# A change to a kernel

A Trainium2 kernel in raw Bass. Each change is traced through the code before it is run; then its result is given, and at the end why.

## The inputs

From the reference program:

~~~python
kernel_name = 'mk_adj_preln_d2_adj_r2_aa3cb6'
~~~

The reference program's inputs, by name, type and shape:

~~~text
x: float32 [128, 128, 128]
adj: float32 [128, 128]
L0_gnn_W1: float32 [128, 128]
L0_gnn_b1: float32 [128]
L0_gnn_W2: float32 [128, 128]
L0_gnn_b2: float32 [128]
L1_gnn_Wg0: float32 [128, 128]
L1_gnn_bg0: float32 [128]
L1_gnn_Wg1: float32 [128, 128]
L1_gnn_bg1: float32 [128]
L1_gnn_Wih: float32 [4, 512, 128]
L1_gnn_Whh: float32 [4, 512, 128]
L1_gnn_bih: float32 [4, 512]
L1_gnn_bhh: float32 [4, 512]
~~~

## The kernel

This version passes the check below. Parts that the changes do not touch are left out, as marked.

~~~python
from contextlib import ExitStack
import concourse.bass as bass
from concourse import mybir
F32 = mybir.dt.float32
ALU = mybir.AluOpType
ACT = mybir.ActivationFunctionType
AX_X = mybir.AxisListType.X
N = 128
F = 16
LEAF = 16
LEVELS = 4
SPLITS = [[64], [32, 96], [16, 48, 80, 112]]
LANES = 2 * LEVELS
QR_SWEEPS = 16
DEFLATE = 8.0 * 2.0 ** -24
QR_EPS2 = (2.0 ** -24) ** 2
# ... lines 17 to 22 stand in the diff
STREAMS = 4
ROUNDS = BATCH // (GB * STREAMS)
GW = GB * D
SKIPS = 4
# ... lines 27 to 33 left out
class Tally:
    def __init__(self, sem, base=0):
        self.sem, self.base, self.n = sem, base, 0
# ... lines 37 to 40 left out
    def last(self, eng):
        eng.wait_ge(self.sem, self.base + self.n)
def build(nc, t_in, out):
    with ExitStack() as ctx:
        def sb(name, shape, dt=F32):
            return ctx.enter_context(nc.sbuf_tensor(name, shape, dt))
        def sem(name):
            return ctx.enter_context(nc.semaphore(name))
        banks = [ctx.enter_context(nc.psum_tensor(f"bank{i}", [128, 512], F32)) for i in range(8)]
        adj = sb("adj", [N, N])
        ident = sb("ident", [N, N + 1])
        ones = sb("ones", [N, N])
        below = sb("below", [N, N + 1])
        iota_f = sb("iota_f", [N, N])
        iota_p = sb("iota_p", [N, 1])
# ... lines 56 to 64 stand in the diff
        hB = sb("hB", [N, N])
        eB = sb("eB", [N, N])
        dB = sb("dB", [N, N])
        m = [sb(f"m{i}", [N, N]) for i in range(10)]
        PV = sb("PV", [N, 8 * GW])
        RC = sb("RC", [N, N * LANES])
        BIG = sb("BIG", [N, 8 * GW])
# ... lines 72 to 75 left out
        U = sb("U", [N, N])
# ... lines 77 to 85 left out
        X = sb("X", [N, BATCH, D])
# ... lines 87 to 93 left out
        bias = sb("bias", [N, 4 * SKIPS])
# ... lines 95 to 101 left out
        x_in = [sem(f"x_in{c}") for c in range(X_CHUNKS)]
        tables = sem("tables")
        weights_in = sem("weights_in")
# ... lines 105 to 111 stand in the diff
        ln_dev = sem("ln_dev")
        ln_done = sem("ln_done")
        eig_done = sem("eig_done")
        def per_stream(name):
            return [sem(f"{name}{i}") for i in range(STREAMS)]
        hid_ready, relu_ready = map(per_stream, ("hid", "relu"))
        out_ready, out_kept, back_ready, x1_ready = map(per_stream, ("o", "ok", "back", "x1"))
        h1_ready, mix_ready, mix_kept, lin_ready, lin_kept = map(per_stream, ("h1", "mix", "mixk", "lin", "link"))
        y_ready, z_ready, z_kept, conv_ready, H_ready = map(per_stream, ("y", "z", "zk", "conv", "H"))
        gates_ready, acts_ready, cell_part, cell_ready = map(per_stream, ("gates", "acts", "cellp", "cell"))
        tanh_ready, hidden_ready, turned_ready, sum_ready = map(per_stream, ("tanh", "hidden", "turned", "sum"))
# ... lines 123 to 130 left out
        consts = sem("consts")
        v_ = sem("v_")
        hv = sem("hv")
# ... lines 134 to 148 stand in the diff
        from_pe = sem("from_pe")
        rs_in = sem("rs_in")
        rs_out = sem("rs_out")
        st1, st2, tw = sem("st1"), sem("st2"), sem("tw")
        pool_s = sem("pool_s")
        pool_q = sem("pool_q")
        stv = sem("stv")
        q_in = sem("q_in")
        q_pe = sem("q_pe")
        q_act = sem("q_act")
# ... lines 159 to 175 stand in the diff
        d16, e16 = leaf[LP, 0:16], leaf[LP, 16:32]
        am = leaf[LP, 32:48]
        tmp = leaf[LP, 48:64]
        oh = leaf[LP, 64:80]
        runs = [leaf2[LP, 0:32], leaf2[LP, 32:64]]
        pick = leaf2[LP, 64:112].rearrange("p (c f) -> p c f", f=LEAF)
        sg = leaf[LP, 96:160]
        y16, span2, span4, span8, gam, neg16, prod, ratio, gain = (leaf3[LP, c * LEAF:(c + 1) * LEAF] for c in range(9))
        pair = leaf3[LP, 17 * LEAF:19 * LEAF].rearrange("p (b r c) -> p b r c", r=2, c=2)
        odd = leaf3[LP, 19 * LEAF:19 * LEAF + 8]
        four = leaf3[LP, 19 * LEAF + 8:19 * LEAF + 12].rearrange("p (r c) -> p r c", c=2)
        det, fresh, length, shrink, lift = (leaf3[LP, 11 * LEAF + c * (LEAF + 1):11 * LEAF + (c + 1) * (LEAF + 1)]
# ... lines 188 to 196 left out
        hT = [BIG[:, (6 + c) * GW:(7 + c) * GW] for c in range(2)]
        ring = [spare[:, (8 + c) * GW:(9 + c) * GW] for c in range(RING)]
        Q1, QH, QA, QU, QI, QV = (ahead[:, c * N:(c + 1) * N] for c in range(6))
# ... lines 200 to 222 left out
        def window(v, p, j, w0, nw):
            first = w0 * p + j
            return nodes(v)[:, first:first + (nw - 1) * p + 1:p, :]
        bank = [[banks[2 * i + c % 2][:] for c in range(4)] for i in range(STREAMS)]
# ... lines 227 to 234 left out
        def _(sp):
# ... lines 236 to 244 left out
            for t, name in ((b2B, "L0_gnn_b2"), (bg0B, "L1_gnn_bg0"), (bg1B, "L1_gnn_bg1")):
                sp.dma_start(t[:], t_in[name].rearrange("(a d) -> a d", a=1).to_broadcast([N, D])).then_inc(weights_in, 16)
# ... lines 247 to 260 left out
        def _(pool):
            p = Tally(consts)
            nc.gpsimd.memset(ones[:], 1.0).then_inc(pool_s, 1)
            pool.wait_ge(pool_s, 1)
            p.did(nc.gpsimd.affine_select(out=ident[:, 0:N], in_=ones[:], compare_op=ALU.is_equal, fill=0.0,
                                          base=0, pattern=[[-1, N]], channel_multiplier=1))
            p.did(nc.gpsimd.affine_select(out=below[:, 0:N], in_=ones[:], compare_op=ALU.is_gt, fill=0.0,
# ... lines 268 to 272 left out
            p.did(nc.gpsimd.iota(grid[:], pattern=[[1, F]], base=0, channel_multiplier=F,
                                 allow_small_or_imprecise_dtypes=True))
            p.did(nc.gpsimd.memset(leaf2[:], 1.0))
# ... lines 276 to 281 stand in the diff
            q = Tally(pool_q)
            def op(ins):
                q.did(ins)
                q.last(pool)
            op(nc.gpsimd.memset(S(NEG1, 2), -1.0))
            op(nc.gpsimd.memset(S(HALF, 2), 0.5))
            op(nc.gpsimd.memset(leaf3[LP, :], 1.0))
# ... lines 289 to 291 left out
            def go(ins):
                return q.did(ins)
# ... lines 294 to 402 left out
            nc.gpsimd.tensor_tensor(L(LFB), L(LF), L(LF + 1), ALU.subtract).then_inc(rs_out, 1)
# ... lines 404 to 406 left out
            nc.gpsimd.tensor_tensor(ln[:, 2, FIRST:BATCH], ln[:, 1, FIRST:BATCH],
                                    half[:].to_broadcast([N, BATCH - FIRST]), ALU.pow).then_inc(last_dev, 1)
        @block.scalar
        def _(act):
            act.wait_ge(rs_in, 1)
            nc.scalar.activation(sc[:, 6:7], sc[:, 4:5], ACT.Sqrt).then_inc(rs_out, 1)
            def x_statistics(b):
                total, lower, at = ln[:, 0, b:b + 1], ln[:, 3, b:b + 1], X[:, b, :]
                if b % (BATCH // X_CHUNKS) == 0:
                    act.wait_ge(x_in[b // (BATCH // X_CHUNKS)], 16)
                nc.scalar.activation(QP[0], at, ACT.Copy, accum_out=total).then_inc(stats_done, 1)
                act.wait_ge(stats_done, 3 * b + 1)
                nc.scalar.activation(lower, total, ACT.Copy, scale=-1.0 / D).then_inc(stats_done, 1)
# ... lines 420 to 439 stand in the diff
            nc.scalar.activation(ln[:, 2, :], ln[:, 1, :], ACT.Sqrt).then_inc(ln_dev, 1)
            copy = ACT.Copy
            act.wait_ge(q_pe, 1)
            nc.scalar.activation(QA, banks[3][:, 0:N], copy).then_inc(q_act, 1)
            act.wait_ge(q_pe, 2)
            nc.scalar.activation(QI, banks[6][:, 0:N], copy).then_inc(q_act, 1)
            act.wait_ge(q_pe, 3)
            nc.scalar.activation(QU, banks[4][:, 0:N], copy).then_inc(q_act, 1)
            act.wait_ge(q_pe, 4)
            nc.scalar.activation(h_neg[:], banks[5][:, 0:1], copy, scale=-1.0).then_inc(q_act, 1)
            for e in range(1, DOUBLINGS + 2):
                if e <= DOUBLINGS:
                    act.wait_ge(q_pe, squares_done(e))
# ... lines 453 to 455 left out
                if e > 1:
                    act.wait_ge(q_pe, sum_done(e - 1))
                    nc.scalar.activation(QI, banks[6][:, 0:N], copy).then_inc(q_act, 1)
            act.wait_ge(q_pe, sum_done(DOUBLINGS) + 1)
            act.wait_ge(q_act, 4)
            nc.scalar.activation(QV, banks[3][:, 0:N], copy, scale=h_neg[:]).then_inc(q_act, 1)
            act.wait_ge(q_pe, sum_done(DOUBLINGS) + 2)
            nc.scalar.activation(QT[:], banks[4][:, 0:N], copy).then_inc(q_act, 1)
            for c in range(2 * SKIPS):
                act.wait_ge(w_turned, c + 1)
                nc.scalar.activation(wT[:, c // SKIPS, c % SKIPS, :], banks[c % 2][:], ACT.Copy).then_inc(w_kept, 1)
            act.wait_ge(ln_done, 1)
            scale = sc[:, SCALE:SCALE + 1]
            nc.scalar.activation(pair_step[:, 1:, 1, 1, 0:LEVELS], EV[:, :, 1:N - 2:2].rearrange("p l b -> p b l"),
                                 ACT.Square, scale=scale).then_inc(ln_dev, 1)
            nc.scalar.activation(pair_step[:, 1:, 1, 1, LEVELS:LANES],
                                 EV[:, :, ::-1][:, :, 2:N:2].rearrange("p l b -> p b l"),
                                 ACT.Square, scale=scale).then_inc(ln_dev, 1)
            nc.scalar.activation(inner[:, :, 0:LEVELS], EV[:, :, 0:N:2].rearrange("p l b -> p b l"),
                                 ACT.Square, scale=scale).then_inc(ln_dev, 1)
            nc.scalar.activation(inner[:, :, LEVELS:LANES], EV[:, :, ::-1][:, :, 1:N:2].rearrange("p l b -> p b l"),
                                 ACT.Square, scale=scale).then_inc(ln_dev, 1)
            act.wait_ge(small_turned, 1)
            nc.scalar.activation(adjT[:], banks[0][:, 0:N], ACT.Copy).then_inc(w_kept, 1)
            nc.scalar.activation(bias[:], banks[0][:, N:N + 4 * SKIPS], ACT.Copy).then_inc(w_kept, 1)
            act.wait_ge(small_turned, 2)
            nc.scalar.activation(G0[:], banks[1][:, 0:N], ACT.Copy).then_inc(w_kept, 1)
            act.wait_ge(ln_done, 1)
            def turn_norm(g):
                for b in range(GB):
                    at = slice(g * GB + b, g * GB + b + 1)
                    ins = nc.scalar.activation(hs[g % STREAMS][:, b * D:(b + 1) * D], X[:, g * GB + b, :],
                                               ACT.Relu, bias=ln[:, 3, at], scale=ln[:, 2, at])
# ... lines 489 to 495 stand in the diff
                                     ACT.Copy).then_inc(first_kept, 1)
            for g in range(GROUPS + 2):
                if g < GROUPS:
# ... lines 499 to 504 left out
            nc.scalar.activation(sc[:, 24:28], sc[:, 20:24], ACT.Sqrt).then_inc(rs_out, 1)
            def batch(it, i, b):
                return it * (STREAMS * GB) + (i * GB + b)
            def normalize(it, i, b, done):
                at = bass.ds(batch(it, i, b), 1)
# ... lines 510 to 513 left out
            for it in range(ROUNDS):
                for i in range(STREAMS):
                    act.wait_ge(hid_ready[i], it + 1)
                    nc.scalar.activation(linS[i], bank[i][3 * it % 2], ACT.Relu, bias=b1[:, 0:1]).then_inc(relu_ready[i], 1)
                if it == ROUNDS - 2:
                    act.wait_ge(ln_var, 2)
                    nc.scalar.activation(ln[:, 2, 0:FIRST], ln[:, 1, 0:FIRST], ACT.Sqrt).then_inc(ln_dev, 1)
# ... lines 521 to 525 left out
            def gates(it, c, i, qs):
                p, j, _, nw = CELLS[c]
                T = GB * nw
                for q in qs:
                    if q == GATE_F and j == 0:
                        continue
                    at = (p - 1) * 4 + q
                    last = nc.scalar.activation(gate_out[q][i][:, 0:T], gate(i, q, T),
                                                ACT.Tanh if q == GATE_G else ACT.Sigmoid, bias=bias[:, at:at + 1])
                if q == GATE_F:
                    last.then_inc(acts_ready[i], 1)
            def cell_tanh(it, c, i):
                T = GB * CELLS[c][3]
# ... lines 539 to 567 left out
        B = [b[:, 0:N] for b in banks]
        M = [x[:] for x in m]
        @block.tensor
        def _(pe):
            n = [0]
            def mms(*jobs):
                n[0] += 1
                pe.wait_ge(to_pe, n[0])
                for j in jobs:
                    if len(j) == 2:
                        last = nc.tensor.transpose(j[0], j[1], ident[:, 0:N])
                    else:
                        last = nc.tensor.matmul(j[0], j[1], j[2], start=True, stop=True)
                last.then_inc(from_pe, 1)
            def keep_clock(n, spot):
# ... lines 583 to 602 stand in the diff
            pe.wait_ge(consts, 8)
            nc.tensor.matmul(banks[3][:, 0:1], adj[:], ones[:, 0:1], start=True, stop=True).then_inc(from_pe, 1)
            keep_clock(8, B[5])
            mms((B[4], ones[:], M[4]))
# ... lines 607 to 624 stand in the diff
                pe.wait_ge(q_act, powers_kept(e - 1) if e > 1 else 3)
                if e < DOUBLINGS:
                    nc.tensor.matmul(B[3], low, up, start=True, stop=True)
                if e <= DOUBLINGS:
                    nc.tensor.matmul(B[4], up, low, start=True, stop=True).then_inc(q_pe, 1)
                if e > 1:
                    pe.wait_ge(q_act, sum_kept(e - 2))
                    nc.tensor.matmul(B[6], low, QI, start=True, stop=False)
                    nc.tensor.matmul(B[6], ident[:, 0:N], QI, start=False, stop=True).then_inc(q_pe, 1)
            pe.wait_ge(q_act, sum_kept(DOUBLINGS))
            nc.tensor.matmul(B[3], QI, QU, start=True, stop=True).then_inc(q_pe, 1)
            pe.wait_ge(q_act, sum_kept(DOUBLINGS) + 1)
            nc.tensor.matmul(B[4], QU, QV, start=True, stop=False)
            nc.tensor.matmul(B[4], ident[:, 0:N], ident[:, 0:N], start=False, stop=True).then_inc(q_pe, 1)
            pe.wait_ge(weights_in, 16 * (2 * SKIPS + 10))
            for c in range(2 * SKIPS):
                if c >= 2:
                    pe.wait_ge(w_kept, c - 1)
                for q in range(4):
                    last = nc.tensor.transpose(banks[c % 2][:, q * D:(q + 1) * D], w_nat[:, c // SKIPS, c % SKIPS, q, :],
                                               ident[:, 0:N])
                last.then_inc(w_turned, 1)
            pe.wait_ge(w_kept, 2 * SKIPS)
            nc.tensor.transpose(banks[0][:, 0:N], adj[:], ident[:, 0:N])
            K = 4 * SKIPS
            nc.tensor.matmul(banks[0][:, N:N + K], bias_nat[:, 0, :], ident[0:K, 0:K], start=True, stop=False)
            nc.tensor.matmul(banks[0][:, N:N + K], bias_nat[:, 1, :], ident[0:K, 0:K],
                             start=False, stop=True).then_inc(small_turned, 1)
            pe.wait_ge(w_kept, 2 * SKIPS + 2)
            nc.tensor.matmul(banks[1][:, 0:N], bg0B[:], adjT[:], start=True, stop=True).then_inc(small_turned, 1)
# ... lines 655 to 667 stand in the diff
                    last = nc.tensor.matmul(banks[4 + g % 2][:, b * D:(b + 1) * D], hT[g % 2][:, b * D:(b + 1) * D], W1[:],
                                            start=True, stop=True)
                last.then_inc(first_ready, 1)
            for g in range(GROUPS + 1):
                if g == 7:
                    for c in range(2):
                        pe.wait_ge(stv, c + 1)
                        ins = nc.tensor.matmul(banks[6][:, 0:1], BIG[:, c * N:(c + 1) * N], ones[:, 0:1],
# ... lines 676 to 683 left out
            pe.wait_ge(first_kept, GROUPS)
            def also(*jobs):
                for j in jobs:
                    last = nc.tensor.matmul(j[0], j[1], j[2], start=True, stop=True)
                last.then_inc(from_pe, 1)
# ... lines 689 to 709 left out
            for it in range(ROUNDS):
                for i in range(STREAMS):
                    g = it * STREAMS + i
                    for b in range(GB):
                        last = nc.tensor.matmul(bank[i][3 * it % 2][:, b * N:(b + 1) * N], X[:, g * GB + b, :], U[:],
                                                start=True, stop=True)
                    last.then_inc(hid_ready[i], 1)
                for i in range(STREAMS):
# ... lines 718 to 720 left out
                    for b in range(GB):
                        last = nc.tensor.matmul(bank[i][(3 * it + 1) % 2][:, b * D:(b + 1) * D],
                                                linS[i][:, b * N:(b + 1) * N], W2[:], start=True, stop=True)
                    last.then_inc(out_ready[i], 1)
# ... lines 725 to 729 left out
            def mix(it, i, later):
# ... lines 731 to 733 left out
                for b in range(GB):
                    last = nc.tensor.matmul(bank[i][0][:, b * N:(b + 1) * N], hs[i][:, b * D:(b + 1) * D], adjT[:],
                                            start=True, stop=True)
                last.then_inc(mix_ready[i], 1)
            def turn_back(it, i):
                pe.wait_ge(hidden_ready[i], it * len(CELLS) + len(CELLS))
                for b in range(GB):
                    last = nc.tensor.transpose(bank[i][1][:, b * D:(b + 1) * D], nodes(HS[i])[:, :, b],
                                               ident[:, 0:N])
                last.then_inc(turned_ready[i], 1)
# ... lines 744 to 746 left out
            def zed(it, i):
                pe.wait_ge(y_ready[i], it + 1)
                for b in range(GB):
                    last = nc.tensor.matmul(bank[i][3][:, b * D:(b + 1) * D], yS[i][:, b * N:(b + 1) * N], Wg1[:],
                                            start=True, stop=True)
                last.then_inc(z_ready[i], 1)
            def conv(it, i):
                pe.wait_ge(z_kept[i], it + 1)
                for b in range(GB):
                    last = nc.tensor.matmul(bank[i][0][:, b * N:(b + 1) * N], zS[i][:, b * D:(b + 1) * D], adjT[:],
                                            start=True, stop=True)
                last.then_inc(conv_ready[i], 1)
            def cell(it, c, i):
                p, j, w0, nw = CELLS[c]
                T = GB * nw
# ... lines 762 to 770 left out
                for q in early:
                    last = nc.tensor.matmul(gate(i, q, T), wT[:, 0, p - 1, q * D:(q + 1) * D], xt,
                                            start=True, stop=(j == 0))
                if j:
                    pe.wait_ge(hidden_ready[i], it * len(CELLS) + c)
                    for q in early:
                        last = nc.tensor.matmul(gate(i, q, T), wT[:, 1, p - 1, q * D:(q + 1) * D],
                                                hS[i][:, 0:T], start=False, stop=True)
                for q in todo:
                    if q in early:
                        continue
                    last = nc.tensor.matmul(gate(i, q, T), wT[:, 0, p - 1, q * D:(q + 1) * D], xt,
                                            start=True, stop=(j == 0))
                    if j:
                        last = nc.tensor.matmul(gate(i, q, T), wT[:, 1, p - 1, q * D:(q + 1) * D],
                                                hS[i][:, 0:T], start=False, stop=True)
                last.then_inc(gates_ready[i], 1)
# ... lines 788 to 807 left out
        def _(dve):
# ... lines 809 to 811 left out
            def op(ins):
                t.did(ins)
                t.last(dve)
            def ask(ins):
                ins.then_inc(to_pe, 1)
                asked[0] += 1
                answered[0] += 1
                dve.wait_ge(from_pe, answered[0])
            def S(i, n=1):
                return sc[:, i:i + n]
            def total(dst, a, b, alu=ALU.add, junk=None):
                op(V.tensor_tensor_reduce(out=(m[9][:] if junk is None else junk), in0=a, in1=b, scale=1.0, scalar=0.0,
# ... lines 824 to 832 stand in the diff
            op(V.tensor_reduce(S(1), adj[:], AX_X, ALU.add))
            total(S(2), adj[:], I)
            op(V.tensor_tensor(S(3), S(1), S(2), ALU.subtract))
# ... lines 836 to 839 left out
            V.tensor_scalar(S(4), S(3), TINY, None, ALU.max).then_inc(rs_in, 1)
            t.did(V.scalar_tensor_tensor(out=M[5], in0=I, scalar=S(3), in1=adj[:], op0=ALU.mult, op1=ALU.subtract))
            dve.wait_ge(rs_in, 1)
            dve.wait_ge(rs_out, 1)
            op(V.reciprocal(S(6), S(6)))
            op(V.tensor_tensor(S(7), S(6), S(6), ALU.mult))
            op(V.tensor_tensor(S(7), S(7), S(4), ALU.mult))
            op(V.tensor_scalar(S(7), S(7), -0.5, 1.5, ALU.mult, ALU.add))
            op(V.tensor_scalar(S(7), S(7), S(6), S(5), ALU.mult, ALU.mult))
            ask(V.tensor_scalar(M[4], I, S(7), None, ALU.mult))
# ... lines 850 to 943 stand in the diff
                ins.then_inc(to_pe, 1)
                asked[0] += 1
                answered[0] += 1
                return answered[0]
            def also():
                answered[0] += 1
                return answered[0]
            def hear(answer):
# ... lines 952 to 961 stand in the diff
                mean, var, off = ln[:, 0, r], ln[:, 1, r], ln[:, 3, r]
                op(V.tensor_tensor(mean, st[:, 1, :], st[:, 4, :], ALU.subtract))
# ... lines 964 to 968 left out
            def inverse(r):
                mean, var, inv, off = (ln[:, c, r] for c in range(4))
                op(V.reciprocal(inv, inv))
# ... lines 972 to 980 left out
            n_e = go(V.scalar_tensor_tensor(out=M[0], in0=eB[:], scalar=-1.0, in1=eB[:], op0=ALU.mult, op1=ALU.max))
            n_E = go(V.tensor_copy(EV[:], eB[:].unsqueeze(1).to_broadcast([N, LEVELS, N])))
            dve.wait_ge(v_, n_dB)
            n_D = go(V.tensor_copy(D4[:], dB[:].unsqueeze(1).to_broadcast([N, LEVELS, N])))
            dve.wait_ge(v_, n_e)
# ... lines 986 to 996 left out
            n_h = go(V.tensor_reduce(S(HI), M[4], AX_X, ALU.max))
# ... lines 998 to 1005 left out
            dve.wait_ge(v_, n_h)
            n_h = go(V.tensor_scalar(S(H1), S(HI), S(LO), 1.001 / (N * F), ALU.subtract, ALU.mult))
            dve.wait_ge(v_, n_h)
            n_sc = go(V.tensor_scalar(S(SCALE), S(H1), N * F / (8 * 1.001), 1e-12, ALU.mult, ALU.max))
            for l in range(LEVELS - 1):
# ... lines 1011 to 1013 left out
                n_s = go(V.tensor_scalar(wrow[:, l, right], eB[:, left], 0.0, -2.0, ALU.is_ge, ALU.mult))
                go(V.tensor_scalar(wrow[:, 3 + l, left], M[0][:, left], 2.0 ** 0.5, None, ALU.mult))
                go(V.tensor_scalar(wrow[:, 3 + l, right], M[0][:, left], 2.0 ** 0.5, None, ALU.mult))
                if l == 0:
                    dve.wait_ge(v_, n_h)
                    n_h = go(V.scalar_tensor_tensor(out=S(LO), in0=S(H1), scalar=-0.5, in1=S(LO),
# ... lines 1020 to 1022 left out
                dve.wait_ge(v_, n_s)
# ... lines 1024 to 1052 left out
            def sturm(sem):
                op(V.tensor_scalar(XS, XG[:], S(SCALE), None, ALU.mult))
                points = XS.unsqueeze(1).to_broadcast([N, PAIRS // 2, F])
                for half_of, one in ((UPPER, 0), (LOWER, 1)):
                    go(V.tensor_tensor(det[:, half_of, 0, :], DS2[:, half_of, 1 - one:2 - one].to_broadcast([N, PAIRS // 2, F]),
                                       points, ALU.subtract))
                    n_a = go(V.tensor_tensor(step_of[:, half_of, 1, 0, :],
                                             DS2[:, half_of, one:one + 1].to_broadcast([N, PAIRS // 2, F]),
                                             points, ALU.subtract))
                dve.wait_ge(v_, n_a)
                n_a = go(V.tensor_tensor(step_of[:, :, 0, 0, :], det[:, :, 0, :], step_of[:, :, 1, 0, :], ALU.mult))
                go(V.tensor_tensor(step_of[:, :, 0, 1, :], det[:, :, 0, :], step_of[:, :, 1, 1, :], ALU.mult))
                dve.wait_ge(v_, n_a)
# ... lines 1066 to 1127 left out
            for f in range(2, F):
                c = f % 2
                dve.wait_ge(v_, n_b[c])
                ins = V.scalar_tensor_tensor(out=below_j[c], in0=iota_f[:], scalar=cnt[:, f:f + 1], in1=below_j[c],
# ... lines 1132 to 1150 left out
            STRETCH = PAIRS // 8
# ... lines 1152 to 1163 left out
            def twisted(sem):
# ... lines 1165 to 1168 left out
                for lanes, rows in ((slice(0, LEVELS), D4[:]), (slice(LEVELS, LANES), D4[:, :, ::-1])):
                    go(V.tensor_scalar(pair_step[:, :, 1, 0, lanes], rows[:, :, 0:N:2].rearrange("p l b -> p b l"),
                                       S(SCALE), S(LAMS), ALU.mult, ALU.subtract))
                    n_s = go(V.tensor_scalar(second[:, :, lanes], rows[:, :, 1:N:2].rearrange("p l b -> p b l"),
                                             S(SCALE), S(LAMS), ALU.mult, ALU.subtract))
                dve.wait_ge(v_, n_s)
                n_s = go(V.tensor_tensor(pair_step[:, :, 0, 0, :], second, pair_step[:, :, 1, 0, :], ALU.mult))
                go(V.tensor_tensor(pair_step[:, 1:, 0, 1, :], second[:, 1:, :], pair_step[:, 1:, 1, 1, :], ALU.mult))
                dve.wait_ge(v_, n_s)
# ... lines 1178 to 1183 left out
                for b in range(1, PAIRS):
                    dve.wait_ge(sem, told)
                    before = minor[:, b - 1, :, :]
                    if b % STRETCH == 0:
                        k, live = b // STRETCH, split_at[2 * b] + 1
# ... lines 1189 to 1195 left out
                        before = entry[:, k]
# ... lines 1197 to 1214 left out
                n_e = go(V.reciprocal(over_entry, entry[:, :, 0, :]))
# ... lines 1216 to 1219 left out
                dve.wait_ge(v_, n_e)
# ... lines 1221 to 1223 left out
                n_r = go(V.tensor_tensor(ratio[:, ::STRETCH, 0, :], entry[:, :, 0, :], over[:, ::STRETCH, 1, :], ALU.mult))
# ... lines 1225 to 1418 left out
            def cell(it, c, i):
                p, j, _, nw = CELLS[c]
                T = GB * nw
# ... lines 1422 to 1430 left out
            def hidden(it, c, i):
                p, j, w0, nw = CELLS[c]
                T = GB * nw
# ... lines 1434 to 1509 left out
~~~

## The check

Each version is built for the chip and then run in the instruction-level simulator with its race detector on. The run must end, and the outputs must be finite and agree with the reference within bounds. A version can fail by a data race, a semaphore race, a deadlock, NaN or inf, wrong values, a read of memory that it has not written, or a refusal by the build. The simulator fills memory that was never written with NaN and refuses most reads of bytes that still belong to an earlier tile. The race detector takes semaphore waits and drains, with what follows from them, as order. Queue order serves between TensorE's matmuls and transposes, except in the row-tile case below; on another engine it does not order a compute instruction's write after an earlier compute instruction's read, whatever the distance. It also counts as data races, when nothing orders them, two engines on one PSUM bank and 32-partition quadrant, reads included; two matmuls from different row tiles of one tiling mode into one bank and quadrant; and two Pool instructions in which different Q7 cores both read or both write the same 16 partitions, the cores being counted from each operand's start partition. A wait on an engine's compute instruction covers its earlier compute instructions. Most reads of SBUF or PSUM bytes last written under another tensor's name are refused, padding included.

## Change 1, to the kernel above

~~~diff
--- before.py
+++ after.py
@@ -17,6 +17,8 @@
 TINY = 1e-30
 REGULAR = 1e-12
 REFINES = 3
+NUDGE = 1e-10
+FLOOR = 1e-26
 HELD = 4
 BATCH, D = 128, 128
 GB = 4
@@ -56,9 +58,12 @@
         grid = sb("grid", [N, F])
         Lap = sb("Lap", [N, N])
         A = sb("A", [N, N])
-        uB = sb("uB", [N, 2, N])
-        UC = sb("UC", [N, N, 3])
-        Um = UC[:, :, 2]
+        rowsB = sb("rowsB", [N, 3 * N])
+        Um = sb("Um", [N, N])
+        invB = sb("invB", [N, N, 2])
+        uyB = sb("uyB", [N, N])
+        nudge = sb("nudge", [N, N])
+        floor = sb("floor", [N, 2])
         wB = sb("wB", [N, N])
         sc = sb("sc", [N, 64])
         h_neg = sb("h_neg", [N, 1])
@@ -105,7 +110,7 @@
         w_turned = sem("w_turned")
         w_kept = sem("w_kept")
         small_turned = sem("small_turned")
-        normed, turned_h, h_kept, first_ready, first_kept = map(sem, ("normed", "turned_h", "h_kept", "first", "firstk"))
+        normed, turned_h, hT_kept, first_ready, first_kept = map(sem, ("normed", "turned_h", "hT_kept", "first", "firstk"))
         ring_in = [sem(f"ring_in{c}") for c in range(RING)]
         last_dev = sem("last_dev")
         ln_var = sem("ln_var")
@@ -134,15 +139,15 @@
         x_ready = sem("x_ready")
         xb_ready = sem("xb_ready")
         s_ready = sem("s_ready")
-        sg_ready = sem("sg_ready")
-        row_ready = sem("row_ready")
-        pb_ready = sem("pb_ready")
+        yrow_ready = sem("yrow_ready")
+        ycol_ready = sem("ycol_ready")
+        inv_ready = sem("inv_ready")
+        h_kept = sem("h_kept")
+        taken = sem("taken")
         sigma_ready = sem("sigma_ready")
-        e_ready = sem("e_ready")
         u_ready = sem("u_ready")
         p_ready = sem("p_ready")
         a_ready = sem("a_ready")
-        acol_ready = sem("acol_ready")
         leaf_ready = sem("leaf_ready")
         leaf_sign = sem("leaf_sign")
         to_pe = sem("to_pe")
@@ -159,17 +164,24 @@
         stored = sem("stored")
         block = ctx.enter_context(nc.Block())
         STEPS = N - 1
-        ST, DEN, SGE1, SGE, K3, NHP, PT, R, ACOL = range(10, 19)
-        MU = 8
-        HUM, HU, HV, HG = range(20, 24)
-        def two_sigma(k):
+        XL, HX, T1, E1, KAPPA, V_, ACOL, YM, HN = range(10, 19)
+        def sigma(k):
             return sc[:, 24 + k % 2:25 + k % 2]
-        def sign(k):
+        def minus_sign(k):
             return sc[:, 26 + k % 2:27 + k % 2]
-        def half_x(k):
-            return sc[:, 28 + k % 2:29 + k % 2]
+        def u_row(k):
+            at = (1 + k % 2) * N
+            return rowsB[:, at:at + N]
+        def s_and_ut(k):
+            step = (1 + k % 2) * N + 1
+            return rowsB[:, k:k + step + 1:step]
+        ROW, COLUMN, Y_COL = range(1, 4)
+        def taken_by(k, what):
+            return 1 + 3 * k + what
+        alpha = invB[:, :, 0]
+        eta = invB[:, :, 1]
         def live(k):
-            return slice(k + 1, N)
+            return slice(k + 2, N)
         def S_(i):
             return sc[:, i:i + 1]
         LP = slice(0, 1)
@@ -276,6 +288,7 @@
             p.did(nc.gpsimd.memset(sg, 1.0))
             p.did(nc.gpsimd.memset(half[:], 0.5))
             pool.wait_ge(consts, 8)
+            nc.gpsimd.tensor_scalar(nudge[:], ident[:, 0:N], NUDGE, None, ALU.mult).then_inc(pool_s, 1)
             pool.wait_ge(leaf_ready, 1)
             S = lambda i, n=1: sg[:, i:i + n]
             PAR, NEG1, HALF, P_, OG = 0, 2, 4, 14, 18
@@ -420,20 +433,26 @@
                 act.wait_ge(stats_done, 3 * b + 2)
                 nc.scalar.activation(QP[1], at, ACT.Square, bias=lower,
                                      accum_out=ln[:, 1, b:b + 1]).then_inc(stats_done, 1)
+            act.wait_ge(yrow_ready, 1)
+            nc.scalar.activation(dB[:, 0:1], banks[6][:, 0:1], ACT.Copy).then_inc(taken, 1)
             for k in range(STEPS):
                 t = k + 1
                 act.wait_ge(s_ready, k + 1)
-                nc.scalar.activation(two_sigma(k), banks[7][:, 1:2], ACT.Sqrt, scale=4.0).then_inc(sigma_ready, 1)
-                nc.scalar.activation(half_x(k), banks[7][:, 0:1], ACT.Abs, scale=0.5).then_inc(sigma_ready, 1)
-                nc.scalar.activation(S_(ST), banks[7][:, 1:2], ACT.Copy, bias=TINY).then_inc(sigma_ready, 1)
-                act.wait_ge(a_ready, k + 1)
-                nc.scalar.activation(S_(ACOL), A[:, t:t + 1], ACT.Copy, scale=below[:, t:t + 1]).then_inc(acol_ready, 1)
+                nc.scalar.activation(minus_sign(k), banks[7][:, 0:1], ACT.Sign, bias=floor[:, 1:2], scale=-1.0).then_inc(sigma_ready, 1)
+                nc.scalar.activation(sigma(k), banks[7][:, 1:2], ACT.Sqrt, bias=floor[:, 0:1]).then_inc(sigma_ready, 1)
                 if t + 1 < N:
                     act.wait_ge(xb_ready, k + 1)
-                    nc.scalar.activation(uB[:, k % 2, t + 1:N], banks[0][:, t + 1:N], ACT.Copy).then_inc(row_ready, 1)
-                act.wait_ge(sg_ready, k + 1)
-                act.wait_ge(sigma_ready, 3 * k + 1)
-                nc.scalar.activation(eB[:, k:k + 1], sign(k), ACT.Identity, scale=two_sigma(k)).then_inc(e_ready, 1)
+                    nc.scalar.activation(u_row(k)[:, t + 1:N], banks[0][:, t + 1:N], ACT.Copy, scale=-1.0).then_inc(taken, 1)
+                    act.wait_ge(a_ready, k + 1)
+                    nc.scalar.activation(S_(ACOL), A[:, t:t + 1], ACT.Copy, scale=below[:, t:t + 1]).then_inc(taken, 1)
+                if t + 1 < N:
+                    act.wait_ge(ycol_ready, k + 1)
+                    nc.scalar.activation(S_(YM), banks[4][:, 0:1], ACT.Copy, scale=below[:, t:t + 1]).then_inc(taken, 1)
+                act.wait_ge(inv_ready, k + 1)
+                nc.scalar.activation(hB[:, k:k + 1], alpha[:, t:t + 1], ACT.Copy, scale=eta[:, t:t + 1]).then_inc(h_kept, 1)
+                if t + 1 < N:
+                    act.wait_ge(h_kept, 2 * k + 1)
+                    nc.scalar.activation(S_(HN), hB[:, k:k + 1], ACT.Copy, scale=eta[:, t:t + 1]).then_inc(h_kept, 1)
                 for b in range(stat_at(k), stat_at(k + 1)):
                     x_statistics(b)
             act.wait_ge(ln_var, 1)
@@ -489,7 +508,7 @@
                 ins.then_inc(normed, 1)
             def turn_keep(g):
                 act.wait_ge(turned_h, g + 1)
-                nc.scalar.activation(hT[g % 2], banks[g % 2][:], ACT.Copy).then_inc(h_kept, 1)
+                nc.scalar.activation(hT[g % 2], banks[g % 2][:], ACT.Copy).then_inc(hT_kept, 1)
             def first_keep(g):
                 act.wait_ge(first_ready, g + 1)
                 nc.scalar.activation(X[:, g * GB:(g + 1) * GB, :], batches(banks[4 + g % 2][:]),
@@ -583,20 +602,24 @@
                 for _ in range(n):
                     nc.tensor.matmul(spot, ones[:], ones[:], start=True, stop=True)
             def householder(k):
+                t = k + 1
+                from_t = slice(t, N)
+                x_c = ident[:, N:N + 1]
+                x_wide = x_c.to_broadcast([N, N])
+                idle = (1800 - 12 * (N - t)) // 512 + 1
                 pe.wait_ge(x_ready, k + 1)
-                t = k + 1
-                x_wide = ident[:, N:N + 1].to_broadcast([N, N])
-                u_c = UC[:, k, 2:3]
                 nc.tensor.matmul(banks[7][:, 0:2], x_wide, ident[:, t:N + 1:N - t], start=True, stop=True).then_inc(s_ready, 1)
                 if t + 1 < N:
                     nc.tensor.matmul(banks[0][:, t + 1:N], x_wide, ident[:, t + 1:N], start=True, stop=True).then_inc(xb_ready, 1)
                 keep_clock(1, B[5])
-                pe.wait_ge(u_ready, k + 1)
                 pe.wait_ge(a_ready, k + 1)
-                nc.tensor.matmul(banks[1][:, live(k)], u_c.to_broadcast([N, N]), A[:, live(k)],
-                                 start=True, stop=True).then_inc(pb_ready, 1)
-                nc.tensor.matmul(banks[2][:, 0:1], A[:], u_c, start=True, stop=True).then_inc(p_ready, 1)
-                keep_clock(4, B[5])
+                nc.tensor.matmul(banks[2][:, from_t], x_wide, A[:, from_t], start=True, stop=True).then_inc(yrow_ready, 1)
+                if t + 1 < N:
+                    nc.tensor.matmul(banks[4][:, 0:1], A[:], x_c, start=True, stop=True).then_inc(ycol_ready, 1)
+                    pe.wait_ge(u_ready, k + 1)
+                    nc.tensor.matmul(banks[1][:, from_t], Um[:, k:k + 1].to_broadcast([N, N]), A[:, from_t],
+                                     start=True, stop=True).then_inc(p_ready, 1)
+                keep_clock(idle - 1, B[5])
             pe.wait_ge(pool_s, 1)
             keep_clock(3, B[5])
             pe.wait_ge(adj_in, 16)
@@ -607,18 +630,16 @@
             keep_clock(1, B[5])
             mms((B[3], M[6]))
             keep_clock(5, B[5])
-            for k in range(LEAF):
+            pe.wait_ge(a_ready, 1)
+            nc.tensor.matmul(banks[6][:, 0:1], ident[:, 0:1].to_broadcast([N, N]), A[:, 0:1], start=True, stop=True).then_inc(yrow_ready, 1)
+            for k in range(STEPS):
                 householder(k)
-            mms((B[3], ones[:], M[2]))
-            keep_clock(6, B[5])
-            for k in range(LEAF, STEPS):
-                householder(k)
-            mms((B[3], ones[:], M[2]), (B[4], Um, Um))
+            mms((B[4], Um[:], Um[:]))
             pe.wait_ge(q_in, 1)
             nc.tensor.transpose(B[3], Q1, ident[:, 0:N]).then_inc(q_pe, 1)
             nc.tensor.matmul(B[6], Q1, ident[:, 0:N], start=True, stop=False)
             nc.tensor.matmul(B[6], ident[:, 0:N], ident[:, 0:N], start=False, stop=True).then_inc(q_pe, 1)
-            nc.tensor.transpose(B[4], Um, ident[:, 0:N]).then_inc(q_pe, 1)
+            nc.tensor.transpose(B[4], Um[:], ident[:, 0:N]).then_inc(q_pe, 1)
             nc.tensor.matmul(banks[5][:, 0:1], hB[:], ident[:, 0:1], start=True, stop=True).then_inc(q_pe, 1)
             for e in range(1, DOUBLINGS + 2):
                 up, low = (QA, Q1) if e == 1 else (QP[(e - 1) % 2], QL[(e - 1) % 2])
@@ -655,13 +676,13 @@
             def turn(g):
                 pe.wait_ge(normed, g + 1)
                 if g >= 2:
-                    pe.wait_ge(h_kept, g - 1)
+                    pe.wait_ge(hT_kept, g - 1)
                 for b in range(GB):
                     last = nc.tensor.transpose(banks[g % 2][:, b * D:(b + 1) * D], hs[g % STREAMS][:, b * D:(b + 1) * D],
                                                ident[:, 0:N])
                 last.then_inc(turned_h, 1)
             def first_product(g):
-                pe.wait_ge(h_kept, g + 1)
+                pe.wait_ge(hT_kept, g + 1)
                 if g >= 2:
                     pe.wait_ge(first_kept, g - 1)
                 for b in range(GB):
@@ -824,9 +845,11 @@
                                           op0=ALU.mult, op1=alu, accum_out=dst))
             I = ident[:, 0:N]
             op(V.memset(sc[:], 0.0))
-            op(V.memset(eB[:], 0.0))
+            op(V.memset(rowsB[:], 0.0))
             op(V.memset(hB[:], 0.0))
-            op(V.memset(UC[:], 0.0))
+            op(V.memset(Um[:], 0.0))
+            op(V.memset(floor[:, 0:1], FLOOR))
+            op(V.memset(floor[:, 1:2], -FLOOR))
             op(V.memset(wrow[:], 0.0))
             dve.wait_ge(adj_in, 16)
             dve.wait_ge(consts, 8)
@@ -850,94 +873,83 @@
             ask(V.scalar_tensor_tensor(out=M[6], in0=M[5], scalar=S(7), in1=B[4], op0=ALU.mult, op1=ALU.mult))
             op(V.tensor_tensor(Lap[:], M[6], B[3], ALU.add))
             op(V.tensor_scalar(Lap[:], Lap[:], 0.5, None, ALU.mult))
-            op(V.tensor_tensor(ident[:, N:N + 1], Lap[:, 0:1], below[:, 0:1], ALU.mult))
+            dve.wait_ge(pool_s, 2)
+            V.scalar_tensor_tensor(out=ident[:, N:N + 1], in0=Lap[:, 0:1], scalar=below[:, 0:1], in1=nudge[:, 1:2],
+                                   op0=ALU.mult, op1=ALU.add).then_inc(x_ready, 1)
             V.tensor_copy(A[:], Lap[:]).then_inc(a_ready, 1)
-            V.tensor_copy(sc[:, 40:41], sc[:, 1:2]).then_inc(x_ready, 1)
-            op(V.tensor_copy(UC[:, 0:N - 1, 0], below[:, 1:N]))
             h = Tally(hv)
             def step(ins):
                 h.did(ins)
                 return h.n
-            def householder(k, before):
+            def reflector(k):
                 t = k + 1
-                nxt = slice(t, t + 1)
-                uk = uB[:, k % 2]
-                h_k = hB[:, k:k + 1]
+                last = t + 1 == N
+                x_c, x_t = ident[:, N:N + 1], banks[7][:, 0:1]
+                minus_s, minus_ut = rowsB[:, k:k + 1], u_row(k)[:, t:t + 1]
+                dve.wait_ge(x_ready, k + 1)
+                n_xl = step(V.tensor_tensor(S(XL), x_c, below[:, t:t + 1], ALU.mult))
+                dve.wait_ge(sigma_ready, 2 * k + 2)
+                n_s = step(V.tensor_scalar(minus_s, minus_sign(k), sigma(k), None, ALU.mult))
+                n_ut = step(V.scalar_tensor_tensor(out=minus_ut, in0=minus_sign(k), scalar=sigma(k), in1=x_t,
+                                                   op0=ALU.mult, op1=ALU.subtract))
+                dve.wait_ge(hv, n_s)
+                V.scalar_tensor_tensor(out=Um[:, k:k + 1], in0=ident[:, t:t + 1], scalar=minus_s, in1=x_c,
+                                       op0=ALU.mult, op1=ALU.subtract).then_inc(u_ready, 1)
+                dve.wait_ge(hv, n_ut)
+                V.reciprocal(invB[:, t, :], s_and_ut(k)).then_inc(inv_ready, 1)
+                dve.wait_ge(inv_ready, k + 1)
+                n_hx = step(V.tensor_scalar(S(HX), S(XL), alpha[:, t:t + 1], eta[:, t:t + 1], ALU.mult, ALU.mult))
+                if not last:
+                    dve.wait_ge(taken, taken_by(k, ROW))
+                dve.wait_ge(yrow_ready, k + 2)
+                n_uy = step(V.tensor_tensor_reduce(out=wB[:, t:N], in0=banks[2][:, t:N], in1=u_row(k)[:, t:N], scale=1.0,
+                                                   scalar=0.0, op0=ALU.mult, op1=ALU.add, accum_out=uyB[:, t:t + 1]))
+                if last:
+                    return
+                dve.wait_ge(taken, taken_by(k, Y_COL))
+                dve.wait_ge(hv, n_uy)
+                n_t1 = step(V.scalar_tensor_tensor(out=S(T1), in0=S(HX), scalar=uyB[:, t:t + 1], in1=S(YM),
+                                                   op0=ALU.mult, op1=ALU.add))
+                dve.wait_ge(hv, n_t1)
+                V.tensor_scalar(x_c, S(T1), alpha[:, t:t + 1], nudge[:, t + 1:t + 2], ALU.mult, ALU.add).then_inc(x_ready, 1)
+            def update(k):
+                t = k + 1
                 x_c = ident[:, N:N + 1]
-                u_c = UC[:, k, 2:3]
-                u_t = uk[:, nxt]
-                sigma2, sg = two_sigma(k), sign(k)
-                x_t = banks[7][:, 0:1]
-                dve.wait_ge(sigma_ready, 3 * k + 1)
-                dve.wait_ge(hv, before)
-                V.scalar_tensor_tensor(out=u_c, in0=S(SGE), scalar=sigma2, in1=x_c,
-                                       op0=ALU.mult, op1=ALU.add).then_inc(u_ready, 1)
-                dve.wait_ge(sigma_ready, 3 * k + 3)
-                V.tensor_scalar(sg, x_t, 0.0, 0.5, ALU.is_ge, ALU.subtract).then_inc(sg_ready, 1)
-                n_den = step(V.scalar_tensor_tensor(out=S(DEN), in0=half_x(k), scalar=sigma2, in1=S(ST),
-                                                    op0=ALU.mult, op1=ALU.add))
-                dve.wait_ge(sg_ready, k + 1)
-                n_ut = step(V.scalar_tensor_tensor(out=u_t, in0=sg, scalar=sigma2, in1=x_t, op0=ALU.mult, op1=ALU.add))
-                dve.wait_ge(hv, n_den)
-                n_h = step(V.reciprocal(h_k, S(DEN)))
-                dve.wait_ge(hv, n_ut)
-                n_mu = step(V.tensor_scalar(S(MU, 2), UC[:, k, 0:2], u_t, None, ALU.mult))
-                dve.wait_ge(hv, n_h)
-                dve.wait_ge(u_ready, k + 1)
-                dve.wait_ge(acol_ready, k + 1)
-                n_hu = step(V.tensor_tensor(S(HUM, 2), UC[:, k, 1:3], h_k.to_broadcast([N, 2]), ALU.mult))
-                dve.wait_ge(hv, n_mu)
-                if t + 1 < N:
-                    dve.wait_ge(row_ready, k + 1)
-                step(V.tensor_tensor(S(HV, 2), S(MU, 2), h_k.to_broadcast([N, 2]), ALU.mult))
-                dve.wait_ge(pb_ready, k + 1)
-                dve.wait_ge(hv, n_hu)
-                n_pt = step(V.scalar_tensor_tensor(out=S(PT), in0=B[1][:, nxt], scalar=S(HUM), in1=S(ACOL),
-                                                   op0=ALU.mult, op1=ALU.subtract))
-                step(V.tensor_tensor_reduce(out=wB[:, live(k)], in0=banks[1][:, live(k)], in1=uk[:, live(k)],
-                                            scale=h_k, scalar=0.0, op0=ALU.mult, op1=ALU.add, accum_out=S(K3)))
-                dve.wait_ge(hv, n_pt)
+                dve.wait_ge(x_ready, k + 2)
+                dve.wait_ge(taken, taken_by(k, COLUMN))
+                n_e = step(V.tensor_scalar(S(E1), x_c, S(ACOL), eta[:, t:t + 1], ALU.subtract, ALU.mult))
                 dve.wait_ge(p_ready, k + 1)
-                n_r = step(V.scalar_tensor_tensor(out=S(R), in0=banks[2][:, 0:1], scalar=S(HV), in1=S(PT),
+                dve.wait_ge(h_kept, 2 * k + 2)
+                n_k = step(V.tensor_scalar(S(KAPPA), banks[1][:, t:t + 1], S(HN), None, ALU.mult))
+                step(V.scalar_tensor_tensor(out=A[:, live(k)], in0=banks[1][:, live(k)], scalar=S(HX), in1=A[:, live(k)],
+                                            op0=ALU.mult, op1=ALU.add))
+                dve.wait_ge(hv, n_k)
+                n_v = step(V.scalar_tensor_tensor(out=S(V_), in0=Um[:, k:k + 1], scalar=S(KAPPA), in1=S(E1),
                                                   op0=ALU.mult, op1=ALU.add))
-                n_nhp = step(V.scalar_tensor_tensor(out=S(NHP), in0=banks[2][:, 0:1], scalar=-1.0, in1=h_k,
-                                                    op0=ALU.mult, op1=ALU.mult))
-                dve.wait_ge(hv, n_r)
-                V.scalar_tensor_tensor(out=x_c, in0=S(HG), scalar=S(K3), in1=S(R),
-                                       op0=ALU.mult, op1=ALU.subtract).then_inc(x_ready, 1)
-                dve.wait_ge(hv, n_nhp)
-                n_a = step(V.scalar_tensor_tensor(out=A[:, live(k)], in0=uk[:, live(k)], scalar=S(NHP), in1=A[:, live(k)],
-                                                  op0=ALU.mult, op1=ALU.add))
-                n_wb = step(V.scalar_tensor_tensor(out=wB[:, live(k)], in0=uk[:, live(k)], scalar=S(K3),
-                                                   in1=banks[1][:, live(k)], op0=ALU.mult, op1=ALU.subtract))
-                following = prepare(k + 1) if k + 1 < STEPS else None
-                dve.wait_ge(hv, max(n_a, n_wb))
-                V.scalar_tensor_tensor(out=A[:, live(k)], in0=wB[:, live(k)], scalar=S(HU), in1=A[:, live(k)],
+                dve.wait_ge(hv, n_v)
+                V.scalar_tensor_tensor(out=A[:, live(k)], in0=u_row(k)[:, live(k)], scalar=S(V_), in1=A[:, live(k)],
                                        op0=ALU.mult, op1=ALU.add).then_inc(a_ready, 1)
-                return following
-            def prepare(k):
-                dve.wait_ge(x_ready, k + 1)
-                n_sge1 = step(V.tensor_scalar(S(SGE1), ident[:, N:N + 1], 0.0, 0.5, ALU.is_ge, ALU.subtract))
-                step(V.tensor_tensor(UC[:, k, 1:2], ident[:, N:N + 1], below[:, k + 1:k + 2], ALU.mult))
-                dve.wait_ge(hv, n_sge1)
-                return step(V.tensor_tensor(S(SGE), S(SGE1), ident[:, k + 1:k + 2], ALU.mult))
-            before = prepare(0)
+            def diagonal(out, r, row, own):
+                h.last(dve)
+                op(V.tensor_tensor(row, alpha[r], uyB[r], ALU.mult))
+                op(V.tensor_tensor(own, wB[r], eta[r], ALU.mult))
+                op(V.tensor_tensor(row, own, row, ALU.subtract))
+                op(V.tensor_tensor(out, row, alpha[r], ALU.mult))
             for k in range(LEAF):
-                before = householder(k, before)
-            dve.wait_ge(e_ready, LEAF)
-            dve.wait_ge(a_ready, LEAF + 1)
-            dve.wait_ge(x_ready, LEAF + 1)
-            ask(V.tensor_tensor(M[2], A[:], I, ALU.mult))
-            op(V.tensor_copy(d16, banks[3][LP, 0:LEAF]))
-            op(V.tensor_tensor(e16, eB[LP, 0:LEAF], eB[LP, 0:LEAF], ALU.mult))
+                reflector(k)
+                update(k)
+            dve.wait_ge(taken, 1)
+            op(V.tensor_copy(d16[:, 0:1], dB[LP, 0:1]))
+            diagonal(d16[:, 1:LEAF], (LP, slice(1, LEAF)), tmp[:, 0:LEAF - 1], am[:, 0:LEAF - 1])
+            op(V.tensor_tensor(e16, rowsB[LP, 0:LEAF], rowsB[LP, 0:LEAF], ALU.mult))
             op(V.memset(e16[:, LEAF - 1:LEAF], 0.0))
-            op(V.scalar_tensor_tensor(out=S(8), in0=eB[:, LEAF - 1:LEAF], scalar=-1.0, in1=eB[:, LEAF - 1:LEAF],
+            op(V.scalar_tensor_tensor(out=S(8), in0=rowsB[:, LEAF - 1:LEAF], scalar=-1.0, in1=rowsB[:, LEAF - 1:LEAF],
                                       op0=ALU.mult, op1=ALU.max))
             V.tensor_tensor(d16[:, LEAF - 1:LEAF], d16[:, LEAF - 1:LEAF], sc[LP, 8:9], ALU.subtract).then_inc(leaf_ready, 1)
             for k in range(LEAF, STEPS):
-                before = householder(k, before)
-            dve.wait_ge(e_ready, STEPS)
-            dve.wait_ge(a_ready, N)
+                reflector(k)
+                if k + 1 < STEPS:
+                    update(k)
             def go(ins):
                 return t.did(ins)
             def tell(ins):
@@ -952,10 +964,14 @@
                 dve.wait_ge(from_pe, answer)
             def told():
                 dve.wait_ge(to_pe, asked[0])
-            rows = tell(V.tensor_tensor(M[2], A[:], I, ALU.mult))
-            op(V.scalar_tensor_tensor(out=QH, in0=hB[:], scalar=-1.0, in1=below[:, 0:N], op0=ALU.mult, op1=ALU.mult))
+            dve.wait_ge(u_ready, STEPS)
+            rows = tell(V.tensor_scalar(eB[:], rowsB[:, 0:N], -1.0, None, ALU.mult))
+            dve.wait_ge(h_kept, 2 * STEPS - 1)
+            n_QH = go(V.scalar_tensor_tensor(out=QH, in0=hB[:], scalar=-1.0, in1=below[:, 0:N], op0=ALU.mult, op1=ALU.mult))
+            diagonal(dB[:, 1:N], (slice(0, N), slice(1, N)), M[2][:, 1:N], M[3][:, 1:N])
+            n_dB = t.n
             hear(rows)
-            n_dB = go(V.tensor_copy(dB[:], B[3]))
+            dve.wait_ge(v_, n_QH)
             V.tensor_tensor(Q1, B[4], QH, ALU.mult).then_inc(q_in, 1)
             def variance(r):
                 st = stats[:].rearrange("p b s -> p s b")[:, :, r]
~~~

### Trace

1. The hunks in order.
- Constants: `NUDGE`, `FLOOR`.
- Buffers: `uB`, `UC` go; `rowsB` [N,384], `Um`, `invB`, `uyB`, `nudge`, `floor` come.
- Semaphores: the later `h_kept` becomes `hT_kept`; `sg/row/pb/e/acol_ready` become `yrow/ycol/inv_ready`, `h_kept`, `taken`.
- Helpers: `sc` columns 10..18 and 24..27 renamed, new `u_row`, `s_and_ut`, `taken_by`; `live(k)` starts at k+2.
- Pool: writes `nudge`, second increment of `pool_s`.
- ACT: per-step loop rewritten; banks 6, 7, 0, 4.
- ACT and PE: `hT_kept` renames.
- PE: householder uses banks 7, 0, 2, 4, 1, 5; one `mms` job dropped.
- DVE: memsets, first x, `reflector`, `update`, `diagonal`, leaf and final parts.

2. Counts. `taken` starts with 1 for `dB[:, 0:1]`, then ROW, COLUMN, Y_COL per k, so k=0 gives 2, 3, 4 and `taken_by(0, Y_COL)` is 1+0+3=4; k=125 ends at 379. At k=126, t=127, all three are skipped, and DVE skips ROW and returns before Y_COL. `yrow_ready` has one early increment, so `k + 2` is right, 128 at the end. `h_kept` gets 2 per k and 1 at the last: 253 = `2 * STEPS - 1`. `a_ready` is 1 plus 126 updates = 127, which householder(126) asks. `x_ready` reaches 127 too. `u_ready` reaches 127. Each of these semaphores is raised by one engine only.

3. The PE job count. Does dropping the leaf `mms` leave `to_pe` out of step? The diff also drops the leaf `ask`, and the remaining `mms((B[4], Um[:], Um[:]))` pairs with `rows = tell(...)`. One was taken from each side.

4. Indices. `s_and_ut(0)`: step 129, columns 0 and 129, which is `u_row(0)` at N+1 = t. For k=125: step 257, columns 125 and 382 = 256+126, inside 384. k=126: columns 126 and 255 = 128+127. `idle` is 1 at t=1 and 4 at t=127, so `keep_clock` gets 0 to 3.

5. Deadlock. DVE in reflector(k) needs sigma (PE bank 7 from x only), then raises `u_ready` and `inv_ready` before waiting on ROW, `yrow_ready` and Y_COL. ACT reaches Y_COL needing only `xb_ready`, `a_ready` k+1 and `ycol_ready`; PE reaches ycol needing `a_ready` k+1, already raised by update(k-1). The update's `h_kept` 2k+2 follows `inv_ready`; `p_ready` follows `u_ready`. No cycle; ACT's initial wait on `yrow_ready` needs only `a_ready` 1.

6. Races on x (`ident[:, N]`). DVE overwrites it after `taken_by(k, Y_COL)`: ACT took bank 4 after `ycol_ready`, which covers the bank 7, 0 and 2 matmuls as well. DVE's own reads (E1 in update(k-1), XL, Um) precede `dve.wait_ge(hv, n_t1)`, a wait that covers them.

7. Races on A. First write in update(k) follows `p_ready` k+1, the last PE read of A in that step. Is the read of A ordered after update(k-1)'s write, which raised only `a_ready`? PE waited `a_ready` k+1 before the matmul behind `p_ready`, so it follows. The second write waits `hv` n_v, issued after the first. ACT reads column t, while `live(k)` starts at t+1.

8. PSUM banks. Bank 7: ACT reads, then DVE reads after `sigma_ready` 2k+2; PE rewrites it after `x_ready` k+2. Bank 0: ROW is before Y_COL, hence before the next x. Bank 2: n_uy is waited before T1. Bank 4: read by ACT before Y_COL; PE's final job there comes after `tell`. Bank 1: DVE's reads come before `a_ready` k+2, which PE waits on before writing again. Bank 6's early read is before `taken` 1, and the `Q1` stage comes much later. The PSUM page's bank and quadrant rule is met by semaphores.

9. Scratch columns. ACT's ACOL(k+1) waits `a_ready` k+2, after E1(k). YM(k+1) waits a ycol behind the same count. HN(k+1) waits `inv_ready` k+2, raised by DVE after KAPPA(k). HX is rewritten after `dve.wait_ge(inv_ready, k + 1)`, covering its last readers; XL, T1, E1, KAPPA and V_ follow completed steps in like manner. `u_row` alternates by parity; its rewrite at k is behind `x_ready` k+1, raised after update(k-2). The Vector page warns that a same-engine read needs a semaphore; every dependent pair in `reflector` and `update` has one (n_s, n_ut, n_uy, n_t1, n_k, n_v, `inv_ready`, `x_ready`).

10. Algebra. rowsB[k] = -s, u_row = -uᵀ, Um = -u, alpha = -1/s, eta = -1/u_t, h = alpha·eta = 1/(s u_t). With y = Ax, uyB = -u·y, and the new x = alpha(y + HX·uyB) = -y/s + h x (u·y)/s. The direct form a - h x p_t - h p u_t + h²(uᵀp)u u_t with p = y + s a reduces to the same. E1 = (a - x')/u_t and Um·KAPPA = -h u p_t/u_t sum to h p - h²(uᵀp)u; multiplied by -uᵀ, plus HX·(-pᵀ), that is the two-sided update on rows above t. Row t of A becomes stale, but later x and u are zero there, and YM and ACOL are masked by `below`.

11. Diagonal. out = alpha(y_t - u·y/s) = u·y/s² - y_t/s, which is the updated entry. wB[:, t] = -y_t u_t is last written at k = t-1 since the next write begins at t+1. Entry 0 is A00 by `dB[:, 0:1]`. eB = s, as 0.5·sign·2sigma gave before; hB is the same; UmᵀUm ignores the sign.

12. Is anything non-finite? x carries 1e-10, so sigma is at least about 1e-10, h at most about 1e20, HN about 1e30: finite in fp32. Sign has bias -1e-26, so x_t = 0 gives -1.

13. First reads. invB, uyB and wB columns 1..127 are written before `diagonal` reads 1..127; for the leaf, 1..15 after sixteen reflectors. `Um` and `hB` column 127 and `rowsB` column 127 come from memsets. `nudge` is waited on by `dve.wait_ge(pool_s, 2)`, Pool having waited on `consts` 8 for `ident`. `floor` is set by waited ops. eB needs no memset, being written whole. M[2], M[3] take columns 1.. only and are read there.

14. Legality. No Pool PSUM operand; at most one PSUM input per DVE instruction; ACT takes pointer bias and scale. Space grows by 386 floats, about 1.5 KiB; the total cannot be formed. Hidden lines might still name `uB` or `UC`, or rebind a new name; nothing printed does.

15. Waits removed. `e_ready` and final `a_ready`/`x_ready` go with their producers. The read of eB by `n_e` follows `hear(rows)`, which PE answered after that write. `Q1` waits `n_QH` and `hear(rows)`; `n_dB` is a waited count.

16. No fault was met. The riskiest new access is the overwrite of x by DVE under PE's reads, closed by `dve.wait_ge(taken, taken_by(k, Y_COL))`; the remaining risk is numerical margin and hidden lines. The forecast is that the version passes.

Verdict before the run: it passes the check (chance of passing: 85 in 100).

### Result

The version passed the check.

## Why change 1 passed

A near version failed with a data race:

~~~text
PsumBankConflict: PSUM bank conflict (core 0): Activation READ(bank7) and the earlier DVE READ(bank7) both use PSUM bank 7, partitions 0-31, and nothing orders them: the earlier instruction is DVE instruction #27 and engine Activation is only synchronized with DVE instructions through #25.
Prior Instruction I-10076 : DVE TensorScalarPtr wait:S[s_ready]>=1 out=[dt.float32@sc_set+26:[[64, 128], [1, 1]]] in=[dt.float32@bank7_set:[[512, 128], [1, 1]], 0, 0.5] op0=AluOpType.is_lt reverse0=False op1=AluOpType.subtract reverse1=False apply_transpose=False is_tensor_scalar_addr=False is_scalar_tensor_tensor=False is_tensor_tensor_scan=False negate_second_output=False  update:S[hv]++1
[cut]
~~~

From that version to this one (the hunks that bear on the fault; 7 others are left out):

~~~diff
--- before.py
+++ after.py
@@ -167,7 +166,7 @@
         STEPS = N - 1
         XL, HX, T1, E1, KAPPA, V_, ACOL, YM, HN = range(10, 19)
-        def two_sigma(k):
+        def sigma(k):
             return sc[:, 24 + k % 2:25 + k % 2]
-        def sign(k):
+        def minus_sign(k):
             return sc[:, 26 + k % 2:27 + k % 2]
         def u_row(k):
@@ -440,5 +439,6 @@
                 t = k + 1
                 act.wait_ge(s_ready, k + 1)
-                nc.scalar.activation(two_sigma(k), banks[7][:, 1:2], ACT.Sqrt, bias=floor[:], scale=4.0).then_inc(sigma_ready, 1)
+                nc.scalar.activation(minus_sign(k), banks[7][:, 0:1], ACT.Sign, bias=floor[:, 1:2], scale=-1.0).then_inc(sigma_ready, 1)
+                nc.scalar.activation(sigma(k), banks[7][:, 1:2], ACT.Sqrt, bias=floor[:, 0:1]).then_inc(sigma_ready, 1)
                 if t + 1 < N:
                     act.wait_ge(xb_ready, k + 1)
@@ -889,14 +886,10 @@
                 last = t + 1 == N
                 x_c, x_t = ident[:, N:N + 1], banks[7][:, 0:1]
-                sg, sigma2 = sign(k), two_sigma(k)
                 minus_s, minus_ut = rowsB[:, k:k + 1], u_row(k)[:, t:t + 1]
                 dve.wait_ge(x_ready, k + 1)
                 n_xl = step(V.tensor_tensor(S(XL), x_c, below[:, t:t + 1], ALU.mult))
-                dve.wait_ge(s_ready, k + 1)
-                n_sg = step(V.tensor_scalar(sg, x_t, 0.0, 0.5, ALU.is_lt, ALU.subtract))
-                dve.wait_ge(sigma_ready, k + 1)
-                dve.wait_ge(hv, n_sg)
-                n_s = step(V.tensor_scalar(minus_s, sg, sigma2, None, ALU.mult))
-                n_ut = step(V.scalar_tensor_tensor(out=minus_ut, in0=sg, scalar=sigma2, in1=x_t,
+                dve.wait_ge(sigma_ready, 2 * k + 2)
+                n_s = step(V.tensor_scalar(minus_s, minus_sign(k), sigma(k), None, ALU.mult))
+                n_ut = step(V.scalar_tensor_tensor(out=minus_ut, in0=minus_sign(k), scalar=sigma(k), in1=x_t,
                                                    op0=ALU.mult, op1=ALU.subtract))
                 dve.wait_ge(hv, n_s)
~~~

The easiest place to break is PSUM bank 7. ACT reads both of its columns there, and DVE reads `banks[7][:, 0:1]` as `x_t`.

In the near version `Sqrt` read the bank on ACT after `s_ready`, while DVE's `V.tensor_scalar(sg, x_t, 0.0, 0.5, ALU.is_lt, ALU.subtract)` waited for the same `s_ready` only. The message shows that DVE read (`wait:S[s_ready]>=1`, output `sc_set+26`) as #27, with Activation synchronized only through #25. The ACT partner is likely that `Sqrt`; its text is cut.

Here ACT takes the sign itself with `ACT.Sign`, then `Sqrt`, each raising `sigma_ready`. DVE's one remaining bank-7 read in `reflector`, in `n_ut`, follows `dve.wait_ge(sigma_ready, 2 * k + 2)`, so both ACT reads have finished. In the other direction, `dve.wait_ge(hv, n_ut)` precedes the next `x_ready`. PE waits for that before its matmul raises the next `s_ready`, which ACT needs.

The deciding rule is the check's: two engines on one bank and quadrant, reads included. The PSUM skill page measures the same collision on trn2, ScalarE read against VectorE read included.

The trace in hindsight. The forecast was right. Step 8 decided it: "DVE reads after `sigma_ready` 2k+2" is the wait the near version lacked. Step 16 ranked the overwrite of x as riskier, though step 8 held the closer risk.

Step 12, "sigma is at least about 1e-10", is not guaranteed. If T1·alpha cancels the nudge and the rest of x is zero, only `FLOOR` remains, giving sigma 1e-13, h near 1e26 and HN near 1e39, beyond fp32; the run, whose outputs were finite, does not show that case.

Step 5, "needing only `xb_ready`, `a_ready` k+1 and `ycol_ready`", omits `act.wait_ge(s_ready, k + 1)` and the previous trip's `inv_ready`, `h_kept` and `x_in` waits. The conclusion of no cycle stands.

Step 1, "one `mms` job dropped", miscounts: one `mms` call goes, and the final call loses its `M[2]` job too, so two jobs go. Step 3's pairing of calls is right.

Step 15, "final `a_ready`/`x_ready` go with their producers", is wrong in part. The `x_ready` wait that goes stood at the leaf, beside `a_ready` at `LEAF + 1`, and both counts are still raised. The leaf now reads no `A`, and `h.last(dve)` in `diagonal` covers the DVE steps that it does read.

The pass settles step 14's doubt over left-out uses of `uB` or `UC`, and the margin for the inputs run.

To carry over. When a change has two engines read one PSUM bank after the same producer's semaphore, check that one reader waits for the other's completion, and that the next write waits for both.
